# A change to a kernel

A Trainium2 kernel in raw Bass. Each change is traced through the code before it is run; then its result is given, and at the end why.

## The inputs

The reference program's inputs, by name, type and shape:

~~~text
x: float32 [8, 256, 128]
cond_1024: float32 [8, 128]
mask_BxS_ik0: int32 [8, 256]
L0_cond_norm_w: float32 [128]
L0_cond_scale_w: float32 [128, 128]
L0_cond_scale_b: float32 [128]
L0_cond_shift_w: float32 [128, 128]
L0_cond_shift_b: float32 [128]
L0_cond_qkv_w: float32 [384, 128]
L0_cond_proj_w: float32 [128, 128]
L0_cond_proj_b: float32 [128]
L0_cond_mlp_w1: float32 [1024, 128]
L0_cond_mlp_b1: float32 [1024]
L0_cond_mlp_w2: float32 [128, 512]
L0_cond_mlp_b2: float32 [128]
~~~

## The kernel

This version passes the check below. Lines that stand in the diff are not repeated here, as marked.

~~~python
from contextlib import ExitStack
import concourse.bass as bass
from concourse import mybir
F32 = mybir.dt.float32
BF16 = mybir.dt.bfloat16
I32 = mybir.dt.int32
U32 = mybir.dt.uint32
ALU = mybir.AluOpType
ACT = mybir.ActivationFunctionType
AX = mybir.AxisListType
C = 128
B, N = 8, 256
TOK = B * N
H, D = 16, 8
MLP = 4 * C
G = H // 2
CH = 512
NC = TOK // CH
BC = CH // N
KT = N // 128
VW = D + 1
EPS = 1e-6
MASKED = -float(2 ** 100)
ONES_BF16 = 0x3F803F80
RUNS = [(0, 3), (3 * D, 2), (5 * D, 1)]
ROW_MASK = 6 * D
# ... lines 27 to 32 stand in the diff
    return 2 * u + (max(u, 1) - 1) // 4
def turn_item(k):
    return min(2 * (4 * k + 5), 2 * UNITS) + k
# ... lines 36 to 42 stand in the diff
            return ctx.enter_context(nc.sbuf_tensor(name, shape, dt))
        def sem(name):
            return ctx.enter_context(nc.semaphore(name))
        x_sb = sb("x_sb", [C, TOK])
        c_sb = sb("c_sb", [C, B])
        vec = sb("vec", [C, NVEC])
        mask_sb = sb("mask_sb", [B, N], I32)
        scale_w = sb("scale_w", [C, C])
        shift_w = sb("shift_w", [C, C])
# ... lines 52 to 96 stand in the diff
        s_x = [sem(f"s_x{c}") for c in range(NC)]
        s_wa = sem("s_wa")
        s_wb = sem("s_wb")
        s_const = sem("s_const")
        s_fill = sem("s_fill")
        s_sig = sem("s_sig")
        s_cond = sem("s_cond")
        s_small = sem("s_small")
        s_tab = sem("s_tab")
        s_sq = sem("s_sq")
        s_ss = sem("s_ss")
        s_rs = sem("s_rs")
        s_inv = sem("s_inv")
# ... lines 110 to 123 stand in the diff
        s_mp = sem("s_mp")
        s_mr = [sem(f"s_mr{i}") for i in range(2)]
        s_b = sem("s_b")
        s_e = sem("s_e")
        s_pv = sem("s_pv")
        s_od = sem("s_od")
        s_ow = [sem(f"s_ow{i}") for i in range(2)]
        s_or = [sem(f"s_or{c}") for c in range(NC)]
        s_on = sem("s_on")
        s_proj = sem("s_proj")
        s_y = sem("s_y")
        s_sq2 = sem("s_sq2")
        s_ss2 = sem("s_ss2")
        s_rs2 = sem("s_rs2")
        s_xn2 = sem("s_xn2")
        s_h2 = sem("s_h2")
        s_w1 = sem("s_w1")
        s_th = sem("s_th")
        s_silu = sem("s_silu")
        s_gated = sem("s_gated")
        s_w2 = sem("s_w2")
        s_out = sem("s_out")
        s_store = sem("s_store")
        block = ctx.enter_context(nc.Block())
        def stack_row(par, r):
# ... lines 149 to 219 stand in the diff
            sp.wait_ge(s_store, 16 * NC)
        @block.gpsimd
        def _(pool):
            nc.gpsimd.memset(mean_w[:, :], 1.0 / C).then_inc(s_const, 1)
            nc.gpsimd.memset(ident[:, :], 0.0).then_inc(s_const, 1)
            nc.gpsimd.memset(eye8[:, :], 0.0).then_inc(s_const, 1)
            pool.wait_ge(s_const, 3)
            nc.gpsimd.affine_select(out=eye8[:, :], in_=eye8[:, :], compare_op=ALU.not_equal, fill=1.0, base=0,
                                    pattern=[[-1, B]], channel_multiplier=1).then_inc(s_const, 1)
            nc.gpsimd.affine_select(out=ident[:, :], in_=ident[:, :], compare_op=ALU.not_equal, fill=1.0, base=0,
                                    pattern=[[-1, C]], channel_multiplier=1).then_inc(s_const, 1)
# ... lines 231 to 267 stand in the diff
            pe.wait_ge(s_cond, 2)
            nc.tensor.matmul(bank[:, 0, 0:B], scale_w[:, :], cond[:, :], start=True, stop=True)
            nc.tensor.matmul(bank[:, 1, 0:B], shift_w[:, :], cond[:, :], start=True, stop=True).then_inc(s_small, 1)
            pe.wait_ge(s_const, 6)
            pe.wait_ge(s_tab, 5)
            nc.tensor.matmul(bank[:, 2, 0:B], ones[:, :], any_diag[:, :], start=True, stop=True).then_inc(s_small, 1)
            def mean_square(c):
                pe.wait_ge(s_sq, c + 1)
                if c >= 2:
# ... lines 277 to 290 stand in the diff
                    pe.wait_ge(s_v_out, c)
                for t in range(CH // C):
                    mm = nc.tensor.matmul(bank[:, 7, t * C:(t + 1) * C], h[:, c % 2, t * C:(t + 1) * C],
                                          qkv_w[:, 2 * C:3 * C], start=True, stop=True)
# ... lines 295 to 309 stand in the diff
                n = turn_item(k)
                pe.wait_ge(s_ad, n - 1)
# ... lines 312 to 330 stand in the diff
                b, g = divmod(2 * q, G)
                k = q // 2
                pe.wait_ge(s_e, 2 * q + 2)
                if q == 0:
                    pe.wait_ge(s_zero, 1)
                if q % 2 == 0 and k >= 2:
                    pe.wait_ge(s_od, k - 1)
                for t in range(KT):
                    for j in range(4):
                        mm = nc.tensor.matmul(bank[32 * j:32 * j + VW, 6 + k % 2, (q % 2) * N:(q % 2 + 1) * N],
                                              v_all[:, b, t, 2 * g + j, :],
# ... lines 342 to 348 stand in the diff
            pe.wait_ge(s_const, 8)
            pe.wait_ge(s_v_out, NC)
            for u in range(UNITS):
                if u + G < UNITS:
                    query_scores(u + G)
                if u % 4 == 0 and u < UNITS - 4:
                    turn_maxima(u // 4 + 1)
# ... lines 356 to 395 stand in the diff
                act.wait_ge(s_x[c], 16)
                if c >= 2:
                    act.wait_ge(s_ss, c - 1)
                nc.scalar.activation(sq[:, c % 2, :], x_sb[:, c * CH:(c + 1) * CH], ACT.Square).then_inc(s_sq, 1)
            def power(t, exponent, s, n):
                nc.scalar.activation(t, t, ACT.Ln).then_inc(s, 1)
                act.wait_ge(s, n)
# ... lines 403 to 474 stand in the diff
            dve.wait_ge(s_tab, 3)
            nc.vector.tensor_reduce(out=any_valid[:, :], in_=valid[:, :], axis=AX.X, op=ALU.max).then_inc(s_tab, 1)
            dve.wait_ge(s_tab, 4)
            nc.vector.reciprocal(sig[:, :], sig[:, :]).then_inc(s_cond, 1)
            dve.wait_ge(s_cond, 1)
            nc.vector.tensor_tensor(cond[:, :], c_sb[:, :], sig[:, :], ALU.mult).then_inc(s_cond, 1)
            dve.wait_ge(s_const, 5)
            nc.vector.tensor_scalar(any_diag[:, :], eye8[:, :], any_valid[:, :], None, ALU.mult).then_inc(s_tab, 1)
            nc.vector.tensor_scalar(valid[:, :], valid[:, :], 1.0, -MASKED, ALU.subtract, ALU.mult).then_inc(s_cond, 1)
# ... lines 484 to 490 stand in the diff
                                    ALU.add, ALU.add).then_inc(s_tab, 1)
            dve.wait_ge(s_tab, 9)
            nc.vector.tensor_scalar(gain[:, :], gain[:, :], 0.1, 10.0, ALU.max, ALU.min).then_inc(s_tab, 1)
            dve.wait_ge(s_tab, 10)
            nc.vector.tensor_scalar(gain[:, :], gain[:, :], vec[:, V_NORM:V_NORM + 1], None, ALU.mult).then_inc(s_tab, 1)
# ... lines 496 to 502 stand in the diff
                for i in range(BC):
                    b = BC * c + i
                    if c >= 2:
# ... lines 506 to 540 stand in the diff
                    dve.wait_ge(s_mp, 2 * (k - 1))
# ... lines 542 to 577 stand in the diff
            def add_out(c):
                dve.wait_ge(s_w2, c + 1)
# ... lines 580 to 595 stand in the diff
def kernel(x, cond_1024, mask_BxS_ik0, L0_cond_norm_w, L0_cond_scale_w, L0_cond_scale_b, L0_cond_shift_w,
           L0_cond_shift_b, L0_cond_qkv_w, L0_cond_proj_w, L0_cond_proj_b, L0_cond_mlp_w1, L0_cond_mlp_b1,
           L0_cond_mlp_w2, L0_cond_mlp_b2):
    import numpy as np
    import concourse.bacc as bacc
    from concourse.bass_utils import run_bass_kernel_spmd
    def turned(a):
# ... lines 603 to 609 stand in the diff
        "mask": np.ascontiguousarray(mask_BxS_ik0),
        "vecs": turned(np.concatenate(vectors, axis=0)),
        "scale_wt": turned(L0_cond_scale_w),
        "shift_wt": turned(L0_cond_shift_w),
        "qkv_wt": turned(L0_cond_qkv_w),
        "proj_wt": turned(L0_cond_proj_w),
        "w1_t": turned(L0_cond_mlp_w1),
        "w2_t": np.ascontiguousarray(w2),
    }
    nc = bacc.Bacc("TRN2", target_bir_lowering=False, num_devices=1)
    args = [nc.dram_tensor(name, a.shape, mybir.dt.from_np(a.dtype), kind="ExternalInput").ap()
            for name, a in arrays.items()]
    out_t = nc.dram_tensor("out_t", (C, TOK), F32, kind="ExternalOutput").ap()
    build(nc, *args, out_t)
    result = run_bass_kernel_spmd(nc, [arrays], core_ids=[0]).results[0]["out_t"]
    return np.ascontiguousarray(result.T).reshape(B, N, C)
~~~

## The check

Each version is built for the chip and then run in the instruction-level simulator with its race detector on. The run must end, and the outputs must be finite and agree with the reference within bounds. A version can fail by a data race, a semaphore race, a deadlock, NaN or inf, wrong values, a read of memory that it has not written, or a refusal by the build. The simulator fills memory that was never written with NaN and refuses most reads of bytes that still belong to an earlier tile.

## Change 1, to the kernel above

~~~diff
--- before.py
+++ after.py
@@ -27,6 +27,8 @@
 ROW_MAX = ROW_MASK + 1
 HALVES = 2 * B
 UNITS = B * G
+MT = MLP // C
+LATE = 4
 V_NORM, V_SCALE_B, V_SHIFT_B, V_PROJ_B, V_B2, V_B1 = 0, 1, 2, 3, 4, 5
 NVEC = V_B1 + 2 * MLP // C
 def unit_item(u):
@@ -36,7 +38,7 @@
 def build(nc, x_t, c_t, mask, vecs, scale_wt, shift_wt, qkv_wt, proj_wt, w1_t, w2_t, out_t):
     q_parts = nc.dram_tensor("q_parts", [H, 3, D, TOK], BF16).ap()
     k_parts = nc.dram_tensor("k_parts", [H, 3, D, TOK], BF16).ap()
-    o_rows = nc.dram_tensor("o_rows", [B, H, VW, N], F32).ap()
+    o_rows = nc.dram_tensor("o_rows", [B, H, 32, N], F32).ap()
     ctx = ExitStack()
     with ctx:
         def sb(name, shape, dt=F32):
@@ -52,45 +54,44 @@
         qkv_w = sb("qkv_w", [C, 3 * C])
         proj_w = sb("proj_w", [C, C])
         w1 = sb("w1", [C, 2 * MLP])
-        w2 = sb("w2", [C, MLP // C, C])
+        w2 = sb("w2", [C, MT, C])
         mean_w = sb("mean_w", [C, C])
         ones = sb("ones", [B, C])
         ident = sb("ident", [C, C], BF16)
         eye8 = sb("eye8", [B, B])
-        ones_row = sb("ones_row", [1, G * N], BF16)
+        ones_row = sb("ones_row", [1, CH], BF16)
         sig = sb("sig", [C, B])
         cond = sb("cond", [C, B])
         gain = sb("gain", [C, B])
         shift = sb("shift", [C, B])
-        half_b1 = sb("half_b1", [C, MLP // C])
+        half_b1 = sb("half_b1", [C, MT])
         valid = sb("valid", [B, N])
         any_valid = sb("any_valid", [B, 1])
         any_diag = sb("any_diag", [B, B])
         mask_add = sb("mask_add", [B, N], BF16)
-        q_scale = sb("q_scale", [C, B])
+        any_all = sb("any_all", [C, B])
         sq = sb("sq", [C, 2, CH])
-        rs = sb("rs", [C, 2, CH])
+        rs = sb("rs", [C, NC, CH])
         xn = sb("xn", [C, 2, CH])
         h = sb("h", [C, 2, CH])
-        qk = sb("qk", [C, 2, 2, CH])
+        o_den = sb("o_den", [C, NC, CH])
         rest = sb("rest", [C, 2, 2, CH])
         parts = sb("parts", [C, 2, 2, 3, CH], BF16)
         v_all = sb("v_all", [C, B, KT, H, VW])
-        k_stack = sb("k_stack", [C, B, G, N], BF16)
-        q_stack = [sb(f"q_stack{p}", [C, B, G, N], BF16) for p in range(2)]
-        neg_max = sb("neg_max", [C, 2, G, KT])
-        max_parts = sb("max_parts", [C, 2, KT, 2, G], BF16)
+        k_stack = sb("k_stack", [C, NC, G, CH], BF16)
+        q_stack = [sb(f"q_stack{p}", [C, NC, G, CH], BF16) for p in range(2)]
+        neg_max = sb("neg_max", [C, 2, KT, 2, G // 2])
+        max_parts = sb("max_parts", [C, 2, KT, 2, 2, G // 2], BF16)
         max_rows = sb("max_rows", [2 * G, 2, N], BF16)
         p_exp = sb("p_exp", [C, 4, 2, KT, N])
         o_sb = sb("o_sb", [C, 2, CH])
         o_num = sb("o_num", [C, NC, CH])
-        o_den = qk.rearrange("p c i t -> p (c i) t")
         y = rest.rearrange("p c i t -> p (c i) t")
         sq2, rs2 = sq, parts.rearrange("p c i j t -> p (c i j t)").bitcast(F32)[:, 0:NC * CH].rearrange("p (c t) -> p c t", c=NC)
-        after_attention = p_exp.rearrange("p u r t q -> p (u r t q)").rearrange("p (s t) -> p s t", t=CH)
-        h2 = after_attention[:, 0:NC, :]
-        x1_half, th, silu = qk[:, 0, :, :], qk[:, 1, :, :], xn
-        gated = after_attention[:, NC:NC + 3, :]
+        free = k_stack[:, 0:NC - 1, :, :].rearrange("p c g t -> p (c g t)").bitcast(F32)\
+                                         .rearrange("p (s t) -> p s t", t=CH)
+        xn2 = h2 = free[:, 0:NC, :]
+        x1_half, th, gated, silu = free[:, 4:6, :], free[:, 6:8, :], free[:, 8:11, :], xn
         out_sb = o_num
         bank = ctx.enter_context(nc.psum_tensor("bank", [C, 8, CH], F32))
         s_in = sem("s_in")
@@ -110,14 +111,16 @@
         s_inv2 = sem("s_inv2")
         s_rec = sem("s_rec")
         s_xn = sem("s_xn")
+        s_mid = sem("s_mid")
         s_h = sem("s_h")
         s_qk = sem("s_qk")
         s_v = sem("s_v")
-        s_qk_out = sem("s_qk_out")
+        s_part0 = [sem("s_part0_q"), sem("s_part0_k")]
+        s_rest = [sem("s_rest_q"), sem("s_rest_k")]
         s_v_out = sem("s_v_out")
         s_split = [sem("s_split_q"), sem("s_split_k")]
         s_pw = [sem(f"s_pw{i}") for i in range(2)]
-        s_stack = [sem(f"s_stack{b}") for b in range(B)]
+        s_stack = [sem(f"s_stack{c}") for c in range(NC)]
         s_zero = sem("s_zero")
         s_a = sem("s_a")
         s_ad = sem("s_ad")
@@ -149,71 +152,54 @@
             return 64 * par + r
         @block.sync
         def _(sp):
+            sp.dma_start(x_sb[:, 0:CH], x_t[:, 0:CH]).then_inc(s_x[0], 16)
             sp.dma_start(c_sb[:, :], c_t).then_inc(s_in, 16)
             sp.dma_start(vec[:, :], vecs).then_inc(s_in, 16)
             sp.dma_start(mask_sb[:, :], mask).then_inc(s_in, 16)
-            sp.dma_start(x_sb[:, 0:CH], x_t[:, 0:CH]).then_inc(s_x[0], 16)
+            sp.dma_start(x_sb[:, CH:2 * CH], x_t[:, CH:2 * CH]).then_inc(s_x[1], 16)
             sp.dma_start(scale_w[:, :], scale_wt).then_inc(s_wa, 16)
             sp.dma_start(shift_w[:, :], shift_wt).then_inc(s_wa, 16)
             sp.dma_start(qkv_w[:, :], qkv_wt).then_inc(s_wa, 16)
-            for c in range(1, NC):
+            for c in range(2, NC):
                 sp.dma_start(x_sb[:, c * CH:(c + 1) * CH], x_t[:, c * CH:(c + 1) * CH]).then_inc(s_x[c], 16)
             sp.dma_start(proj_w[:, :], proj_wt).then_inc(s_wb, 16)
             sp.dma_start(w1[:, :], w1_t).then_inc(s_wb, 16)
             sp.dma_start(w2[:, :, :], w2_t).then_inc(s_wb, 16)
             for c in range(NC):
-                for i, (scratch, s) in enumerate(((q_parts, s_split[0]), (k_parts, s_split[1]))):
-                    sp.wait_ge(s, 4 * (c + 1))
+                for i, scratch in enumerate((q_parts, k_parts)):
+                    sp.wait_ge(s_split[i], 2 * (c + 1))
                     for j in range(3):
                         sp.dma_start(scratch[:, j, :, c * CH:(c + 1) * CH],
                                      parts[:, c % 2, i, j, :]).then_inc(s_pw[c % 2], 16)
                 sp.wait_ge(s_pw[c % 2], 96 * (c // 2 + 1))
                 if c == 0:
                     sp.wait_ge(s_tab, 6)
-                for b in range(BC * c, BC * c + BC):
-                    sp.wait_ge(s_fill, 3 * (b + 1))
-                    for par in range(2):
-                        for first, n in RUNS:
-                            for stack, scratch, j in ((k_stack, k_parts, 3 - n), (q_stack[par], q_parts, 0)):
-                                rows = scratch.rearrange("(g r) j d t -> r (j d) g t", r=2)
-                                sp.dma_start(stack[stack_row(par, first):stack_row(par, first + n * D), b, :, :],
-                                             rows[par, j * D:(j + n) * D, :, b * N:(b + 1) * N]).then_inc(s_stack[b], 16)
-                        r = stack_row(par, ROW_MASK)
-                        sp.dma_start(k_stack[r:r + 1, b, :, :],
-                                     mask_add[b:b + 1, :].unsqueeze(1).to_broadcast([1, G, N])).then_inc(s_stack[b], 16)
-                        sp.dma_start(q_stack[par][r:r + 1, b, :, :],
-                                     ones_row[:, :].rearrange("a (g t) -> a g t", g=G)).then_inc(s_stack[b], 16)
-            def rows_of_maxima(k):
-                b, half = divmod(k, 2)
-                sp.wait_ge(s_ad, turn_item(k) + 1)
-                for j in range(2):
-                    for par in range(2):
-                        r = stack_row(par, ROW_MAX + j)
-                        sp.dma_start(q_stack[par][r:r + 1, b, 4 * half:4 * half + 4, :],
-                                     max_rows[8 * j + 4 * par:8 * j + 4 * par + 4, k % 2, :]).then_inc(s_mr[k % 2], 16)
-            def store_rows(k):
+                sp.wait_ge(s_fill, 3 * (c + 1))
+                for par in range(2):
+                    for first, n in RUNS:
+                        for stack, scratch, j in ((k_stack, k_parts, 3 - n), (q_stack[par], q_parts, 0)):
+                            rows = scratch.rearrange("(g r) j d t -> r (j d) g t", r=2)
+                            sp.dma_start(stack[stack_row(par, first):stack_row(par, first + n * D), c, :, :],
+                                         rows[par, j * D:(j + n) * D, :, c * CH:(c + 1) * CH]).then_inc(s_stack[c], 16)
+                    r = stack_row(par, ROW_MASK)
+                    for i in range(BC):
+                        b = BC * c + i
+                        sp.dma_start(k_stack[r:r + 1, c, :, i * N:(i + 1) * N],
+                                     mask_add[b:b + 1, :].unsqueeze(1).to_broadcast([1, G, N])).then_inc(s_stack[c], 16)
+                    sp.dma_start(q_stack[par][r:r + 1, c, :, :],
+                                 ones_row[:, :].unsqueeze(1).to_broadcast([1, G, CH])).then_inc(s_stack[c], 16)
+            for k in range(HALVES):
                 b, half = divmod(k, 2)
                 sp.wait_ge(s_od, k + 1)
-                for j in range(4):
-                    dst = o_rows[b, 8 * half:8 * half + 8, :, :].rearrange("(q j) r t -> j r q t", j=4)
-                    sp.dma_start(dst[j], o_sb[32 * j:32 * j + VW, k % 2, :].rearrange("r (q t) -> r q t", q=2))\
-                      .then_inc(s_ow[k % 2], 16)
-            def load_channels(b):
-                for i in range(2):
-                    sp.wait_ge(s_ow[i], 64 * (b + 1))
-                c, at = divmod(b, BC)
-                sp.dma_start(o_num[:, c, at * N:(at + 1) * N], o_rows[b, :, 0:D, :]).then_inc(s_or[c], 16)
-                for i in range(H):
-                    sp.dma_start(o_den[D * i:D * (i + 1), c, at * N:(at + 1) * N],
-                                 o_rows[b, i, D:D + 1, :].to_broadcast([D, N])).then_inc(s_or[c], 16)
-            rows_of_maxima(0)
-            rows_of_maxima(1)
-            for k in range(HALVES):
-                if k + 2 < HALVES:
-                    rows_of_maxima(k + 2)
-                store_rows(k)
-                if k % 2:
-                    load_channels(k // 2)
+                dst = o_rows[b, 8 * half:8 * half + 8, :, :].rearrange("(q j) r t -> (j r) q t", j=4)
+                sp.dma_start(dst, o_sb[:, k % 2, :].rearrange("r (q t) -> r q t", q=2)).then_inc(s_ow[k % 2], 16)
+                if half:
+                    for i in range(2):
+                        sp.wait_ge(s_ow[i], 16 * (b + 1))
+                    c, at = divmod(b, BC)
+                    sp.dma_start(o_num[:, c, at * N:(at + 1) * N], o_rows[b, :, 0:D, :]).then_inc(s_or[c], 16)
+                    sp.dma_start(o_den[:, c, at * N:(at + 1) * N],
+                                 o_rows[b, :, D:D + 1, :].to_broadcast([H, D, N])).then_inc(s_or[c], 16)
             for c in range(NC):
                 sp.wait_ge(s_out, c + 1)
                 sp.dma_start(out_t[:, c * CH:(c + 1) * CH], out_sb[:, c, :]).then_inc(s_store, 16)
@@ -231,37 +217,34 @@
             nc.gpsimd.memset(ones[:, :], 1.0).then_inc(s_const, 1)
             nc.gpsimd.memset(ones_row[:, :], 1.0).then_inc(s_const, 1)
             nc.gpsimd.memset(v_all[:, :, :, :, D:VW], 1.0).then_inc(s_const, 1)
-            def fill(b):
-                words = [t[:, b, :, :].rearrange("p g t -> p (g t)").bitcast(U32) for t in (k_stack, *q_stack)]
-                nc.gpsimd.memset(words[0], ONES_BF16).then_inc(s_fill, 1)
-                nc.gpsimd.memset(words[1], 0).then_inc(s_fill, 1)
-                nc.gpsimd.memset(words[2], 0).then_inc(s_fill, 1)
+            def fill(c):
+                for stack, word in ((k_stack, ONES_BF16), (q_stack[0], 0), (q_stack[1], 0)):
+                    nc.gpsimd.memset(stack[:, c, :, :].rearrange("p g t -> p (g t)").bitcast(U32), word)\
+                      .then_inc(s_fill, 1)
+            def last_part(c):
+                pool.wait_ge(s_mid, c + 1)
+                nc.gpsimd.tensor_tensor(parts[:, c % 2, 1, 0, :], rest[:, c % 2, 1, :], parts[:, c % 2, 1, 1, :],
+                                        ALU.subtract).then_inc(s_split[1], 2)
             fill(0)
             for c in range(NC):
-                for b in range(BC * c, BC * c + BC):
-                    at = (b % BC) * N
-                    pool.wait_ge(s_xn, b + 1)
-                    if c >= 2:
-                        pool.wait_ge(s_v, c - 1)
-                    nc.gpsimd.tensor_scalar(h[:, c % 2, at:at + N], xn[:, c % 2, at:at + N], shift[:, b:b + 1], None,
-                                            ALU.add).then_inc(s_h, 1)
-                for b in range(BC * c + 1, min(BC * c + 1 + BC, B)):
-                    fill(b)
+                last_part(c)
+                if c + 1 < NC:
+                    fill(c + 1)
             for k in range(HALVES):
                 pool.wait_ge(s_ad, unit_item(4 * k + 3) + 2)
                 if k >= 2:
                     pool.wait_ge(s_a, turn_item(k - 2) + 1)
-                neg = neg_max[:, k % 2, :, :].rearrange("p g q -> p q g")
-                nc.gpsimd.tensor_copy(max_parts[:, k % 2, :, 0, :], neg).then_inc(s_mp, 1)
+                neg = neg_max[:, k % 2, :, :, :]
+                nc.gpsimd.tensor_copy(max_parts[:, k % 2, :, :, 0, :], neg).then_inc(s_mp, 1)
                 pool.wait_ge(s_mp, 2 * k + 1)
-                nc.gpsimd.tensor_tensor(max_parts[:, k % 2, :, 1, :], neg, max_parts[:, k % 2, :, 0, :],
+                nc.gpsimd.tensor_tensor(max_parts[:, k % 2, :, :, 1, :], neg, max_parts[:, k % 2, :, :, 0, :],
                                         ALU.subtract).then_inc(s_mp, 1)
-            for c in range(NC):
-                for b in range(BC * c, BC * c + BC):
-                    at = (b % BC) * N
-                    pool.wait_ge(s_xn2, b + 1)
-                    nc.gpsimd.tensor_scalar(h2[:, c, at:at + N], h2[:, c, at:at + N], shift[:, b:b + 1], None,
-                                            ALU.add).then_inc(s_h2, 1)
+                pool.wait_ge(s_ad, turn_item(k) + 1)
+                c, at = divmod(k // 2, BC)
+                for par in range(2):
+                    r = stack_row(par, ROW_MAX)
+                    pool.dma_start(q_stack[par][r:r + 2, c, 4 * (k % 2):4 * (k % 2) + 4, at * N:(at + 1) * N],
+                                   max_rows[8 * par:8 * par + 8, k % 2, :]).then_inc(s_mr[k % 2], 16)
         @block.tensor
         def _(pe):
             pe.wait_ge(s_wa, 48)
@@ -277,14 +260,11 @@
                     pe.wait_ge(s_rs, c - 1)
                 nc.tensor.matmul(bank[:, 3 + c % 2, :], mean_w[:, :], sq[:, c % 2, :],
                                  start=True, stop=True).then_inc(s_ss, 1)
-            mean_square(0)
-            for c in range(NC):
-                if c + 1 < NC:
-                    mean_square(c + 1)
+            def qkv(c):
                 pe.wait_ge(s_h, BC * (c + 1))
                 for i in range(2):
                     if c >= 1:
-                        pe.wait_ge(s_qk_out, 3 * (c - 1) + (2, 3)[i])
+                        pe.wait_ge(s_rest[i], (BC, 1)[i] * c)
                     nc.tensor.matmul(bank[:, 5 + i, :], qkv_w[:, i * C:(i + 1) * C], h[:, c % 2, :],
                                      start=True, stop=True).then_inc(s_qk, 1)
                 if c >= 1:
@@ -295,15 +275,17 @@
                 mm.then_inc(s_v, 1)
             def query_scores(u):
                 b, g = divmod(u, G)
-                if g == 0:
-                    pe.wait_ge(s_stack[b], 16 * 16)
+                c, at = b // BC, (b % BC) * N
+                if u % (BC * G) == 0:
+                    pe.wait_ge(s_stack[c], 16 * 18)
                 for par in range(2):
                     n = unit_item(u) + par
                     if n >= 2:
                         pe.wait_ge(s_ad, n - 1)
                     for t in range(KT):
                         mm = nc.tensor.matmul(bank[:, n % 2, t * N:(t + 1) * N],
-                                              q_stack[par][:, b, g, t * 128:(t + 1) * 128], k_stack[:, b, g, :],
+                                              q_stack[par][:, c, g, at + t * 128:at + (t + 1) * 128],
+                                              k_stack[:, c, g, at:at + N],
                                               start=True, stop=True)
                     mm.then_inc(s_a, 1)
             def turn_maxima(k):
@@ -312,19 +294,22 @@
                 pe.wait_ge(s_mp, 2 * (k + 1))
                 for t in range(KT):
                     mm = nc.tensor.transpose(bank[0:2 * G, n % 2, t * 64:(t + 1) * 64].bitcast(BF16),
-                                             max_parts[:, k % 2, t, :, :].rearrange("p j g -> p (j g)"), ident[:, :])
+                                             max_parts[:, k % 2, t, :, :, :].rearrange("p r j g -> p (r j g)"),
+                                             ident[:, :])
                 mm.then_inc(s_a, 1)
             def key_scores(u):
                 b, g = divmod(u, G)
+                c, at = b // BC, (b % BC) * N
                 if g % 4 == 0:
                     k = u // 4
-                    pe.wait_ge(s_mr[k % 2], 64 * (k // 2 + 1))
+                    pe.wait_ge(s_mr[k % 2], 32 * (k // 2 + 1))
                 if u >= 2:
                     pe.wait_ge(s_e, u - 1)
                 for t in range(KT):
                     for par in range(2):
                         mm = nc.tensor.matmul(bank[:, 2 + 2 * (u % 2) + par, t * N:(t + 1) * N],
-                                              k_stack[:, b, g, t * 128:(t + 1) * 128], q_stack[par][:, b, g, :],
+                                              k_stack[:, c, g, at + t * 128:at + (t + 1) * 128],
+                                              q_stack[par][:, c, g, at:at + N],
                                               start=True, stop=True)
                 mm.then_inc(s_b, 1)
             def p_times_v(q):
@@ -342,7 +327,57 @@
                                               p_exp[:, (2 * q + j // 2) % 4, j % 2, t, :],
                                               start=(t == 0), stop=(t == KT - 1), tile_position=(0, 32 * j))
                 mm.then_inc(s_pv, 1)
-            for u in range(G):
+            def project(c):
+                pe.wait_ge(s_on, c + 1)
+                if c == 0:
+                    pe.wait_ge(s_wb, 48)
+                if c == 2:
+                    pe.wait_ge(s_y, 1)
+                if c == 3:
+                    pe.wait_ge(s_rs2, 2)
+                nc.tensor.matmul(bank[:, c % 2 if c < 3 else 0, :], proj_w[:, :], o_num[:, c, :],
+                                 start=True, stop=True).then_inc(s_proj, 1)
+            def mean_square_2(c):
+                pe.wait_ge(s_sq2, c + 1)
+                if c < 2:
+                    pe.wait_ge(s_y, c + 2)
+                else:
+                    pe.wait_ge(s_rs2, 2 * c - 3)
+                nc.tensor.matmul(bank[:, (c + 1) % 2 if c < 3 else 1, :], mean_w[:, :], sq2[:, c % 2, :],
+                                 start=True, stop=True).then_inc(s_ss2, 1)
+            def mlp_in(n):
+                c, m = divmod(n, MT)
+                if m == 0:
+                    pe.wait_ge(s_h2, BC * (c + 1))
+                if n < 2:
+                    pe.wait_ge(s_e, UNITS)
+                else:
+                    pe.wait_ge(s_gated, n - 1)
+                for i in range(2):
+                    nc.tensor.matmul(bank[:, 2 + 2 * (n % 2) + i, :], w1[:, i * MLP + m * C:i * MLP + (m + 1) * C],
+                                     h2[:, c, :], start=True, stop=True).then_inc(s_w1, 1)
+            def mlp_out(n):
+                c, m = divmod(n, MT)
+                pe.wait_ge(s_gated, n + 1)
+                if n == 0:
+                    pe.wait_ge(s_od, HALVES)
+                if m == 0 and c >= 2:
+                    pe.wait_ge(s_out, c - 1)
+                mm = nc.tensor.matmul(bank[:, 6 + c % 2, :], w2[:, m, :], gated[:, n % 3, :],
+                                      start=(m == 0), stop=(m == MT - 1))
+                if m == MT - 1:
+                    mm.then_inc(s_w2, 1)
+            mean_square(0)
+            mean_square(1)
+            mean_square(2)
+            qkv(0)
+            mean_square(3)
+            qkv(1)
+            qkv(2)
+            for u in range(4):
+                query_scores(u)
+            qkv(3)
+            for u in range(4, G):
                 query_scores(u)
                 if u == 4:
                     turn_maxima(0)
@@ -356,40 +391,23 @@
                 key_scores(u)
                 if u % 2 == 0 and u >= 2:
                     p_times_v(u // 2 - 1)
+                if UNITS - G <= u < UNITS - G + 3:
+                    project(u - (UNITS - G))
+                if UNITS - G + 3 <= u < UNITS - G + 6:
+                    mean_square_2(u - (UNITS - G) - 3)
             p_times_v(UNITS // 2 - 1)
-            pe.wait_ge(s_wb, 48)
-            for c in range(NC):
-                pe.wait_ge(s_on, c + 1)
-                nc.tensor.matmul(bank[:, c, :], proj_w[:, :], o_num[:, c, :], start=True, stop=True).then_inc(s_proj, 1)
-            for c in range(NC):
-                pe.wait_ge(s_sq2, c + 1)
-                nc.tensor.matmul(bank[:, 4 + c, :], mean_w[:, :], sq2[:, c % 2, :],
-                                 start=True, stop=True).then_inc(s_ss2, 1)
-            def mlp_out(n):
-                c, m = divmod(n, MLP // C)
-                pe.wait_ge(s_gated, n + 1)
-                if m == 0 and c >= 2:
-                    pe.wait_ge(s_out, c - 1)
-                mm = nc.tensor.matmul(bank[:, 6 + c % 2, :], w2[:, m, :], gated[:, n % 3, :],
-                                      start=(m == 0), stop=(m == MLP // C - 1))
-                if m == MLP // C - 1:
-                    mm.then_inc(s_w2, 1)
-            pe.wait_ge(s_rs2, NC)
-            for n in range(NC * MLP // C):
-                c, m = divmod(n, MLP // C)
-                if m == 0:
-                    pe.wait_ge(s_h2, BC * (c + 1))
-                if n >= 3:
-                    pe.wait_ge(s_gated, n - 2)
-                nc.tensor.matmul(bank[:, 2 * (n % 3), :], w1[:, m * C:(m + 1) * C], h2[:, c, :],
-                                 start=True, stop=True).then_inc(s_w1, 1)
-                nc.tensor.matmul(bank[:, 2 * (n % 3) + 1, :], w1[:, MLP + m * C:MLP + (m + 1) * C], h2[:, c, :],
-                                 start=True, stop=True).then_inc(s_w1, 1)
+            for n in range(NC * MT):
+                mlp_in(n)
                 if n >= 1:
                     mlp_out(n - 1)
-            mlp_out(NC * MLP // C - 1)
+                if n == LATE:
+                    project(NC - 1)
+                if n == LATE + 2:
+                    mean_square_2(NC - 1)
+            mlp_out(NC * MT - 1)
         @block.scalar
         def _(act):
+            nc.scalar.preload_act_table_set("natural_log_exp_and_others")
             act.wait_ge(s_in, 48)
             nc.scalar.activation(sig[:, :], c_sb[:, :], ACT.Exp, scale=-1.0).then_inc(s_sig, 1)
             def square(c):
@@ -403,72 +421,112 @@
                 nc.scalar.activation(t, t, ACT.Exp, scale=exponent).then_inc(s, 1)
             def inverse_norm(c):
                 act.wait_ge(s_rs, c + 1)
-                power(rs[:, c % 2, :], -0.5, s_inv, 2 * c + 1)
-            square(0)
-            square(1)
-            inverse_norm(0)
-            inverse_norm(1)
-            act.wait_ge(s_tab, 7)
-            for c in range(NC):
+                power(rs[:, c, :], -0.5, s_inv, 2 * c + 1)
+            def shifted(c):
+                for b in range(BC * c, BC * c + BC):
+                    at = (b % BC) * N
+                    act.wait_ge(s_xn, b + 1)
+                    if c >= 2:
+                        act.wait_ge(s_v, c - 1)
+                    nc.scalar.activation(h[:, c % 2, at:at + N], xn[:, c % 2, at:at + N], ACT.Identity,
+                                         bias=shift[:, b:b + 1]).then_inc(s_h, 1)
+            def first_parts(c):
+                if c >= 2:
+                    act.wait_ge(s_pw[c % 2], 96 * (c // 2))
                 act.wait_ge(s_qk, 2 * c + 1)
-                if c >= 2:
-                    act.wait_ge(s_split[0], 4 * (c - 1))
                 for i in range(BC):
-                    nc.scalar.activation(qk[:, c % 2, 0, i * N:(i + 1) * N], bank[:, 5, i * N:(i + 1) * N], ACT.Copy,
-                                         scale=q_scale[:, BC * c + i:BC * c + i + 1]).then_inc(s_qk_out, 1)
+                    nc.scalar.activation(parts[:, c % 2, 0, 0, i * N:(i + 1) * N], bank[:, 5, i * N:(i + 1) * N],
+                                         ACT.Copy, scale=any_all[:, BC * c + i:BC * c + i + 1]).then_inc(s_part0[0], 1)
                 act.wait_ge(s_qk, 2 * c + 2)
-                if c >= 2:
-                    act.wait_ge(s_split[1], 4 * (c - 1))
-                nc.scalar.activation(qk[:, c % 2, 1, :], bank[:, 6, :], ACT.Copy).then_inc(s_qk_out, 1)
+                nc.scalar.activation(parts[:, c % 2, 1, 2, :], bank[:, 6, :], ACT.Copy).then_inc(s_part0[1], 1)
+            def values(c):
                 act.wait_ge(s_v, c + 1)
                 nc.scalar.activation(v_all[:, BC * c:BC * (c + 1), :, :, 0:D],
                                      bank[:, 7, :].rearrange("p (b t h d) -> p b t h d", b=BC, t=KT, h=H),
                                      ACT.Copy).then_inc(s_v_out, 1)
-                if c + 2 < NC:
-                    square(c + 2)
-                    inverse_norm(c + 2)
+            square(0)
+            square(1)
+            inverse_norm(0)
+            square(2)
+            act.wait_ge(s_tab, 9)
+            shifted(0)
+            inverse_norm(1)
+            square(3)
+            shifted(1)
+            first_parts(0)
+            values(0)
+            inverse_norm(2)
+            shifted(2)
+            first_parts(1)
+            values(1)
+            inverse_norm(3)
+            shifted(3)
+            for c in range(2, NC):
+                first_parts(c)
+                values(c)
             def drain_output(k):
                 act.wait_ge(s_pv, 2 * k + 2)
                 if k >= 2:
-                    act.wait_ge(s_ow[k % 2], 64 * (k // 2))
+                    act.wait_ge(s_ow[k % 2], 16 * (k // 2))
                 nc.scalar.activation(o_sb[:, k % 2, :], bank[:, 6 + k % 2, :], ACT.Copy).then_inc(s_od, 1)
             def inverse_sum(c):
-                act.wait_ge(s_or[c], 16 * BC * (H + 1))
+                act.wait_ge(s_or[c], 32 * BC)
                 power(o_den[:, c, :], -1.0, s_rec, 2 * c + 1)
+            def square_2(c):
+                act.wait_ge(s_y, c + 1)
+                if c >= 2:
+                    act.wait_ge(s_ss2, c - 1)
+                nc.scalar.activation(sq2[:, c % 2, :], y[:, c, :], ACT.Square).then_inc(s_sq2, 1)
+            def inverse_norm_2(c):
+                act.wait_ge(s_rs2, c + 1)
+                power(rs2[:, c, :], -0.5, s_inv2, 2 * c + 1)
+            def shifted_2(c):
+                for b in range(BC * c, BC * c + BC):
+                    at = (b % BC) * N
+                    act.wait_ge(s_xn2, b + 1)
+                    nc.scalar.activation(h2[:, c, at:at + N], xn2[:, c, at:at + N], ACT.Identity,
+                                         bias=shift[:, b:b + 1]).then_inc(s_h2, 1)
             for u in range(UNITS):
                 act.wait_ge(s_b, u + 1)
                 if u >= 4:
                     act.wait_ge(s_pv, u // 2 - 1)
                 nc.scalar.activation(p_exp[:, u % 4, :, :, :],
                                      bank[:, 2 + 2 * (u % 2):4 + 2 * (u % 2), :].rearrange("p r (t q) -> p r t q", t=KT),
-                                     ACT.Exp).then_inc(s_e, 1)
+                                     ACT.Exp, scale=D ** -0.5).then_inc(s_e, 1)
                 if u % 4 == 1 and u >= 5:
                     drain_output(u // 4 - 1)
                 if u % 16 == 12 and u >= 16:
                     inverse_sum(u // 16 - 1)
+                if UNITS - 5 <= u < UNITS - 2:
+                    square_2(u - (UNITS - 5))
+                if u == UNITS - 1:
+                    inverse_norm_2(0)
             drain_output(HALVES - 1)
-            inverse_sum(NC - 1)
-            for c in range(NC):
-                act.wait_ge(s_y, c + 1)
-                if c >= 2:
-                    act.wait_ge(s_ss2, c - 1)
-                nc.scalar.activation(sq2[:, c % 2, :], y[:, c, :], ACT.Square).then_inc(s_sq2, 1)
-            for c in range(NC):
-                act.wait_ge(s_rs2, c + 1)
-                power(rs2[:, c, :], -0.5, s_inv2, 2 * c + 1)
-            for n in range(NC * MLP // C):
-                m = n % (MLP // C)
+            shifted_2(0)
+            for c in range(1, NC - 1):
+                inverse_norm_2(c)
+                shifted_2(c)
+            for n in range(NC * MT):
+                m = n % MT
                 act.wait_ge(s_w1, 2 * n + 1)
                 if n >= 2:
                     act.wait_ge(s_silu, n - 1)
-                nc.scalar.activation(x1_half[:, n % 2, :], bank[:, 2 * (n % 3), :], ACT.Identity,
+                nc.scalar.activation(x1_half[:, n % 2, :], bank[:, 2 + 2 * (n % 2), :], ACT.Identity,
                                      bias=half_b1[:, m:m + 1], scale=0.5).then_inc(s_th, 1)
-                nc.scalar.activation(th[:, n % 2, :], bank[:, 2 * (n % 3), :], ACT.Tanh,
+                nc.scalar.activation(th[:, n % 2, :], bank[:, 2 + 2 * (n % 2), :], ACT.Tanh,
                                      bias=half_b1[:, m:m + 1], scale=0.5).then_inc(s_th, 1)
+                if n == LATE - 1:
+                    inverse_sum(NC - 1)
+                if n == LATE + 1:
+                    square_2(NC - 1)
+                if n == LATE + 3:
+                    inverse_norm_2(NC - 1)
+                if n == LATE + 4:
+                    shifted_2(NC - 1)
         @block.vector
         def _(dve):
             dve.wait_ge(s_in, 48)
-            nc.vector.tensor_scalar(half_b1[:, :], vec[:, V_B1:V_B1 + MLP // C], 0.5, None, ALU.mult).then_inc(s_tab, 1)
+            nc.vector.tensor_scalar(half_b1[:, :], vec[:, V_B1:V_B1 + MT], 0.5, None, ALU.mult).then_inc(s_tab, 1)
             nc.vector.tensor_scalar(valid[:, :], mask_sb[:, :], 0.0, None, ALU.not_equal).then_inc(s_tab, 1)
             dve.wait_ge(s_sig, 1)
             nc.vector.tensor_scalar(sig[:, :], sig[:, :], 1.0, None, ALU.add).then_inc(s_tab, 1)
@@ -484,7 +542,7 @@
             dve.wait_ge(s_cond, 3)
             nc.vector.tensor_scalar(mask_add[:, :], valid[:, :], any_valid[:, :], None, ALU.mult).then_inc(s_tab, 1)
             dve.wait_ge(s_small, 2)
-            nc.vector.tensor_scalar(q_scale[:, :], bank[:, 2, 0:B], D ** -0.5, None, ALU.mult).then_inc(s_tab, 1)
+            nc.vector.tensor_copy(any_all[:, :], bank[:, 2, 0:B]).then_inc(s_tab, 1)
             nc.vector.tensor_scalar(shift[:, :], bank[:, 1, 0:B], vec[:, V_SHIFT_B:V_SHIFT_B + 1], None,
                                     ALU.add).then_inc(s_tab, 1)
             nc.vector.tensor_scalar(gain[:, :], bank[:, 0, 0:B], vec[:, V_SCALE_B:V_SCALE_B + 1], 1.0,
@@ -496,7 +554,7 @@
             dve.wait_ge(s_tab, 11)
             def guard(c):
                 dve.wait_ge(s_ss, c + 1)
-                nc.vector.tensor_scalar(rs[:, c % 2, :], bank[:, 3 + c % 2, :], EPS * EPS, None,
+                nc.vector.tensor_scalar(rs[:, c, :], bank[:, 3 + c % 2, :], EPS * EPS, None,
                                         ALU.max).then_inc(s_rs, 1)
             def norm(c):
                 dve.wait_ge(s_inv, 2 * c + 2)
@@ -506,35 +564,27 @@
                         dve.wait_ge(s_h, b - 3)
                     nc.vector.scalar_tensor_tensor(out=xn[:, c % 2, i * N:(i + 1) * N],
                                                    in0=x_sb[:, b * N:(b + 1) * N], scalar=gain[:, b:b + 1],
-                                                   in1=rs[:, c % 2, i * N:(i + 1) * N],
+                                                   in1=rs[:, c, i * N:(i + 1) * N],
                                                    op0=ALU.mult, op1=ALU.mult).then_inc(s_xn, 1)
-            def split(c, i):
-                dve.wait_ge(s_qk_out, 3 * c + 2 + i)
+            def split(c):
+                q_part, k_part, rest_q, rest_k = parts[:, c % 2, 0, :, :], parts[:, c % 2, 1, :, :], *(
+                    rest[:, c % 2, i, :] for i in range(2))
                 if c >= 2:
-                    dve.wait_ge(s_pw[c % 2], 96 * (c // 2))
-                src, r = qk[:, c % 2, i, :], rest[:, c % 2, i, :]
-                part = [parts[:, c % 2, i, (2 - j if i else j), :] for j in range(3)]
-                s, done = s_split[i], 4 * c
-                nc.vector.tensor_copy(part[0], src).then_inc(s, 1)
-                dve.wait_ge(s, done + 1)
-                nc.vector.tensor_tensor(r, src, part[0], ALU.subtract).then_inc(s, 1)
-                dve.wait_ge(s, done + 2)
-                nc.vector.tensor_copy(part[1], r).then_inc(s, 1)
-                dve.wait_ge(s, done + 3)
-                nc.vector.tensor_tensor(part[2], r, part[1], ALU.subtract).then_inc(s, 1)
-            guard(0)
-            guard(1)
-            norm(0)
-            for c in range(NC):
-                if c + 1 < NC:
-                    norm(c + 1)
-                if c + 2 < NC:
-                    guard(c + 2)
-                for i in range(2):
-                    split(c, i)
-            dve.wait_ge(s_qk_out, 3 * NC)
-            dve.wait_ge(s_v_out, NC)
-            nc.vector.memset(bank[:, 6:8, :], 0.0).then_inc(s_zero, 1)
+                    dve.wait_ge(s_split[1], 2 * (c - 1))
+                for i in range(BC):
+                    at = slice(i * N, (i + 1) * N)
+                    dve.wait_ge(s_part0[0], BC * c + i + 1)
+                    nc.vector.scalar_tensor_tensor(out=rest_q[:, at], in0=bank[:, 5, at],
+                                                   scalar=any_all[:, BC * c + i:BC * c + i + 1], in1=q_part[:, 0, at],
+                                                   op0=ALU.mult, op1=ALU.subtract).then_inc(s_rest[0], 1)
+                dve.wait_ge(s_part0[1], c + 1)
+                nc.vector.tensor_tensor(rest_k, bank[:, 6, :], k_part[:, 2, :], ALU.subtract).then_inc(s_rest[1], 1)
+                dve.wait_ge(s_rest[0], BC * (c + 1))
+                nc.vector.tensor_copy(q_part[:, 1, :], rest_q).then_inc(s_split[0], 1)
+                dve.wait_ge(s_rest[1], c + 1)
+                nc.vector.tensor_copy(k_part[:, 1, :], rest_k).then_inc(s_mid, 1)
+                dve.wait_ge(s_split[0], 2 * c + 1)
+                nc.vector.tensor_tensor(q_part[:, 2, :], rest_q, q_part[:, 1, :], ALU.subtract).then_inc(s_split[0], 1)
             def maxima(u):
                 k, g = divmod(u, 4)
                 if g == 0 and k >= 2:
@@ -542,36 +592,33 @@
                 for par in range(2):
                     n = unit_item(u) + par
                     dve.wait_ge(s_a, n + 1)
-                    nc.vector.tensor_reduce(out=neg_max[:, k % 2, 4 * par + g, :],
+                    nc.vector.tensor_reduce(out=neg_max[:, k % 2, :, par, g],
                                             in_=bank[:, n % 2, :].rearrange("p (t k) -> p t k", t=KT),
                                             axis=AX.X, op=ALU.max, negate=True).then_inc(s_ad, 1)
             def turned(k):
                 n = turn_item(k)
                 dve.wait_ge(s_a, n + 1)
                 if k >= 2:
-                    dve.wait_ge(s_mr[k % 2], 64 * (k // 2))
+                    dve.wait_ge(s_mr[k % 2], 32 * (k // 2))
                 nc.vector.tensor_copy(max_rows[:, k % 2, :],
                                       bank[0:2 * G, n % 2, 0:2 * 64].bitcast(BF16)).then_inc(s_ad, 1)
-            for u in range(UNITS):
-                maxima(u)
-                if u % 4 == 0 and u >= 4:
-                    turned(u // 4 - 1)
-            turned(HALVES - 1)
-            for c in range(NC):
+            def over_sum(c):
                 dve.wait_ge(s_rec, 2 * c + 2)
                 nc.vector.tensor_tensor(o_num[:, c, :], o_num[:, c, :], o_den[:, c, :], ALU.mult).then_inc(s_on, 1)
-            for c in range(NC):
+            def residual(c):
                 dve.wait_ge(s_proj, c + 1)
-                nc.vector.scalar_tensor_tensor(out=y[:, c, :], in0=bank[:, c, :], scalar=vec[:, V_PROJ_B:V_PROJ_B + 1],
+                nc.vector.scalar_tensor_tensor(out=y[:, c, :], in0=bank[:, c % 2 if c < 3 else 0, :],
+                                               scalar=vec[:, V_PROJ_B:V_PROJ_B + 1],
                                                in1=x_sb[:, c * CH:(c + 1) * CH], op0=ALU.add, op1=ALU.add).then_inc(s_y, 1)
-            for c in range(NC):
+            def guard_2(c):
                 dve.wait_ge(s_ss2, c + 1)
-                nc.vector.tensor_scalar(rs2[:, c, :], bank[:, 4 + c, :], EPS * EPS, None, ALU.max).then_inc(s_rs2, 1)
-            for c in range(NC):
+                nc.vector.tensor_scalar(rs2[:, c, :], bank[:, (c + 1) % 2 if c < 3 else 1, :], EPS * EPS, None,
+                                        ALU.max).then_inc(s_rs2, 1)
+            def norm_2(c):
                 dve.wait_ge(s_inv2, 2 * c + 2)
                 for i in range(BC):
                     b = BC * c + i
-                    nc.vector.scalar_tensor_tensor(out=h2[:, c, i * N:(i + 1) * N],
+                    nc.vector.scalar_tensor_tensor(out=xn2[:, c, i * N:(i + 1) * N],
                                                    in0=y[:, c, i * N:(i + 1) * N], scalar=gain[:, b:b + 1],
                                                    in1=rs2[:, c, i * N:(i + 1) * N],
                                                    op0=ALU.mult, op1=ALU.mult).then_inc(s_xn2, 1)
@@ -580,16 +627,53 @@
                 nc.vector.scalar_tensor_tensor(out=out_sb[:, c, :], in0=bank[:, 6 + c % 2, :],
                                                scalar=vec[:, V_B2:V_B2 + 1], in1=y[:, c, :],
                                                op0=ALU.add, op1=ALU.add).then_inc(s_out, 1)
-            for n in range(NC * MLP // C):
-                c, m = divmod(n, MLP // C)
+            guard(0)
+            guard(1)
+            norm(0)
+            guard(2)
+            norm(1)
+            split(0)
+            guard(3)
+            norm(2)
+            split(1)
+            norm(3)
+            split(2)
+            for u in range(4):
+                maxima(u)
+            split(3)
+            dve.wait_ge(s_v_out, NC)
+            nc.vector.memset(bank[:, 6:8, :], 0.0).then_inc(s_zero, 1)
+            for u in range(4, UNITS):
+                maxima(u)
+                if u % 4 == 0:
+                    turned(u // 4 - 1)
+                if u % 16 == 15 and u >= 31:
+                    over_sum(u // 16 - 1)
+            turned(HALVES - 1)
+            for c in range(3):
+                residual(c)
+            for c in range(3):
+                guard_2(c)
+            for c in range(3):
+                norm_2(c)
+            for n in range(NC * MT):
+                c, m = divmod(n, MT)
                 dve.wait_ge(s_th, 2 * n + 2)
                 nc.vector.scalar_tensor_tensor(out=silu[:, n % 2, :], in0=th[:, n % 2, :], scalar=1.0,
                                                in1=x1_half[:, n % 2, :], op0=ALU.add, op1=ALU.mult).then_inc(s_silu, 1)
                 dve.wait_ge(s_silu, n + 1)
                 dve.wait_ge(s_w1, 2 * n + 2)
-                b1 = vec[:, V_B1 + MLP // C + m:V_B1 + MLP // C + m + 1]
-                nc.vector.scalar_tensor_tensor(out=gated[:, n % 3, :], in0=bank[:, 2 * (n % 3) + 1, :], scalar=b1,
+                b1 = vec[:, V_B1 + MT + m:V_B1 + MT + m + 1]
+                nc.vector.scalar_tensor_tensor(out=gated[:, n % 3, :], in0=bank[:, 3 + 2 * (n % 2), :], scalar=b1,
                                                in1=silu[:, n % 2, :], op0=ALU.add, op1=ALU.mult).then_inc(s_gated, 1)
+                if n == LATE - 1:
+                    over_sum(NC - 1)
+                if n == LATE:
+                    residual(NC - 1)
+                if n == LATE + 2:
+                    guard_2(NC - 1)
+                if n == LATE + 3:
+                    norm_2(NC - 1)
                 if m == 0 and c >= 1:
                     add_out(c - 1)
             add_out(NC - 1)
@@ -603,7 +687,7 @@
         return np.ascontiguousarray(np.asarray(a).T)
     vectors = [np.asarray(v).reshape(-1, C) for v in
                (L0_cond_norm_w, L0_cond_scale_b, L0_cond_shift_b, L0_cond_proj_b, L0_cond_mlp_b2, L0_cond_mlp_b1)]
-    w2 = np.asarray(L0_cond_mlp_w2).T.reshape(MLP // C, C, C).transpose(1, 0, 2)
+    w2 = np.asarray(L0_cond_mlp_w2).T.reshape(MT, C, C).transpose(1, 0, 2)
     arrays = {
         "x_t": turned(np.asarray(x).reshape(TOK, C)),
         "c_t": turned(cond_1024),
~~~

### Trace

1. Hunks in order.
 - Constants `MT`=4 and `LATE`=4. `o_rows` goes from VW to 32 rows per head.
 - SBUF: `rs` and `o_den` have NC slots, `ones_row` is CH wide, and the stacks are indexed by chunk. `qk` is gone. `neg_max` and `max_parts` are reshaped, and `free` aliases `k_stack` chunks 0..2.
 - Semaphores: `s_mid`, `s_part0`, `s_rest` are new; `s_stack` is per chunk; `s_qk_out` is gone.
 - SP: loads reordered, 18 stack DMAs per chunk, one store per half, one denominator load per batch.
 - Pool: `last_part` and `fill(c)`, maxima DMAs moved here, shifts removed.
 - PE: chunked indices; `project` and `mean_square_2` of chunks 0..2 moved into the attention loop; `mlp_in` on banks 2..5.
 - ACT: shifts, first parts of q and k, late-stage work interleaved.
 - DVE: new `split`; `over_sum` inside the maxima loop; the last chunk runs inside the MLP loop.
 - Host: `MT` in the w2 reshape only.

2. Space, in bytes per partition.
 - Inputs and weights: 8192+32+64+1024+512+512+1536+512+4096+2048 = 18528.
 - Constants and small tables: 512+512+256+32+1024+128+32+1024+32+32+512+32 = 4128, giving 22656.
 - sq 4096, rs 8192, xn 4096, h 4096, o_den 8192, rest 8192, parts 12288, v_all 9216 give 81024.
 - Stacks 98304, neg_max and max_parts 256, max_rows 1024, p_exp 16384, o_sb 4096, o_num 8192 give 209280.
 - About 208 KiB, or 212992, is usable, so it fits. `free` has 3*8*512*2/2048 = 12 slots and uses 11.

3. Stack count: 3 runs * 2 stacks * 2 parities = 12, masks 2*2 = 4, ones 2, total 18. This matches `16 * 18`. `s_pw` gets 6 DMAs, 96. `s_mr` gets two DMAs per k, 32. `s_or[c]` gets two per batch, 32*BC. All agree.

4. k split: are all three parts written before SP sends them? Part 2 comes from ACT (`s_part0[1]`), part 1 from DVE (`s_mid`), part 0 from Pool after `pool.wait_ge(s_mid, c + 1)`, which adds 2 to `s_split[1]`. SP waits for 2*(c+1), so the chain is complete. The add of 2 on a compute instruction departs from the usual step of 1. Whether the builder objects is not settled by the printed lines.

5. Bank 5: ACT runs `first_parts` with i=0 and then i=1 with no wait between them, while DVE needs only `s_part0[0] >= BC * c + i + 1`. DVE may read columns 0..255 while ACT reads 256..511 of the same bank. The Trainium skill's PSUM page says reads against reads in one bank and quadrant collide on hardware. Both are reads, so no byte is changed; whether the race detector flags this pair is open. It remains a possible B.

6. Startup order for a cycle:
 - ACT's `square(2)` needs `s_ss` 1, and `shifted(0)` needs `norm(0)`.
 - PE's `qkv(1)` needs `s_rest[0]` 2 from `split(0)`, which needs `first_parts(0)`, which needs `qkv(0)`.
 - `first_parts(3)` needs `qkv(3)`, behind `query_scores(0..3)`. Those need only `s_stack[0]` and `maxima(0..2)`, placed before `split(3)`.
 - No cycle here.

7. Turned maxima: the columns are `r j g`, so row 8*par+4*j+g goes to stack row ROW_MAX+j, slot g. The Pool DMA sends `max_rows[8 * par:8 * par + 8]` to two rows by four slots. The order is right. Pool iteration k waits for `s_ad >= turn_item(k) + 1`, the increment of DVE's `turned(k)`.

8. DVE loop, first trips: u=4 runs `maxima(4)` then `turned(0)`. Items are 8 and 9 for unit 4, and 10 for turn 0. u=8 gives items 17 and 18, then turn 1 is 19. These agree with the formulas.

9. Middle trip, the first `over_sum`. At u=31 the line `if u % 16 == 15 and u >= 31: over_sum(u // 16 - 1)` runs `over_sum(0)`, which starts with `dve.wait_ge(s_rec, 2 * c + 2)`, so `s_rec >= 2`. Can that be met while DVE stands there?
 - `s_rec` is raised only by `inverse_sum`. ACT calls `inverse_sum(0)` at u=28 (28 % 16 == 12), after that trip's exp, which waits `act.wait_ge(s_b, u + 1)`, so `s_b >= 29`.
 - `s_b` rises once per `key_scores`, so 29 needs `key_scores(28)`.
 - For u=28, g=4 and k=7. The wait is `pe.wait_ge(s_mr[k % 2], 32 * (k // 2 + 1))`, so `s_mr[1] >= 128`. Pool iterations 1, 3, 5 give 96; the last 32 come from iteration 7.
 - Pool iteration 7 sends its DMAs only after `s_ad >= turn_item(7) + 1`. `turn_item(7)` = min(66, 128) + 7 = 73, so it needs 74.
 - After `maxima(31)`, unit_item(31) = 62 + 7 = 69, so items 69 and 70 are done and `s_ad` is 71. The remaining three are `maxima(32)` (items 71 and 72) and `turned(7)` (item 73). Both stand in DVE's trip u=32, behind `over_sum(0)`.

10. Is there another way out? `turned(7)` is issued only at u=32 through `turned(u // 4 - 1)`, and only DVE raises `s_ad`. DVE cannot go past a wait on its own stream. The cycle is DVE `over_sum(0)` → ACT `inverse_sum(0)` → PE `key_scores(28)` → Pool maxima DMA 7 → DVE `turned(7)`. It does not depend on timing. The removed form did every division after `turned(HALVES - 1)`, where no such edge existed.

11. Remaining places. The same pattern recurs at u=47 (needing unit 44, `turned(11)` at 48) and at u=63 (needing unit 60, `turned(15)` after the loop). `project(1)` at u=57 writes bank 1, where transpose 15 (item 143) lands. Its wait `s_on >= 2` does not cover `turned(15)`'s read, so there is a possible overwrite there, but the run never gets that far.

12. Weighing: the startup passes apart from the bank 5 read pair, a possible conflict only if reads count, and the increment of 2, a possible refusal. The hang at DVE u=31 is certain on every schedule, with `s_ad` at 71 and `s_rec` at 0. The forecast is a deadlock during attention in batch 3.

Verdict before the run: it deadlocks (chance of passing: 2 in 100).

### Result

The version failed with a data race.

~~~text
PsumBankConflict: PSUM bank conflict (core 0): DVE READ(bank) and the earlier Activation READ(bank) both use PSUM bank 5, partitions 0-31, and nothing orders them: the earlier instruction is Activation instruction #15 and engine DVE is only synchronized with Activation instructions through #14.
Prior Instruction I-1701 : ACT Activation out=[dt.bfloat16@parts_set+256:[[6144, 128], [1, 256]]] in=[dt.float32@bank_set+2816:[[4096, 128], [1, 256]], 0, dt.float32@any_all_set+1:[[8, 128], [1, 1]], 0] func=ActivationFunctionType.Copy  update:S[s_part0_q]++1
Current Instruction I-2143 : DVE TensorScalarPtr wait:S[s_part0_q]>=1 out=[dt.float32@rest_set:[[2048, 128], [1, 256]]] in=[dt.float32@bank_set+2560:[[4096, 128], [1, 256]], dt.float32@any_all_set:[[8, 128], [1, 1]], dt.bfloat16@parts_set:[[6144, 128], [1, 256]]] op0=AluOpType.mult reverse0=False op1=AluOpType.subtract reverse1=False apply_transpose=False is_tensor_scalar_addr=False is_scalar_tensor_tensor=True is_tensor_tensor_scan=False negate_second_output=False  update:S[s_rest_q]++1
~~~

## Trying a fix

Step 5 found it: DVE's `rest_q` read, released at `s_part0_q` >= 1, shares bank 5 with Activation #15, the read of columns 256 onward. DVE must await both. Behind it wait step 9's hang, another at `project(2)`, and step 11's bank 1 overwrite; the patch mends these too.

~~~diff
--- before.py
+++ after.py
@@ -332,4 +332,6 @@
                 if c == 0:
                     pe.wait_ge(s_wb, 48)
+                if c == 1:
+                    pe.wait_ge(s_ad, turn_item(HALVES - 1) + 1)
                 if c == 2:
                     pe.wait_ge(s_y, 1)
@@ -392,6 +394,8 @@
                 if u % 2 == 0 and u >= 2:
                     p_times_v(u // 2 - 1)
-                if UNITS - G <= u < UNITS - G + 3:
+                if UNITS - G <= u < UNITS - G + 2:
                     project(u - (UNITS - G))
+                if u == UNITS - 4:
+                    project(2)
                 if UNITS - G + 3 <= u < UNITS - G + 6:
                     mean_square_2(u - (UNITS - G) - 3)
@@ -572,7 +576,7 @@
                 if c >= 2:
                     dve.wait_ge(s_split[1], 2 * (c - 1))
+                dve.wait_ge(s_part0[0], BC * (c + 1))
                 for i in range(BC):
                     at = slice(i * N, (i + 1) * N)
-                    dve.wait_ge(s_part0[0], BC * c + i + 1)
                     nc.vector.scalar_tensor_tensor(out=rest_q[:, at], in0=bank[:, 5, at],
                                                    scalar=any_all[:, BC * c + i:BC * c + i + 1], in1=q_part[:, 0, at],
@@ -648,9 +652,11 @@
                 if u % 4 == 0:
                     turned(u // 4 - 1)
-                if u % 16 == 15 and u >= 31:
-                    over_sum(u // 16 - 1)
+                if u % 16 == 7 and u >= 39:
+                    over_sum(u // 16 - 2)
             turned(HALVES - 1)
-            for c in range(3):
+            for c in range(2):
                 residual(c)
+            over_sum(2)
+            residual(2)
             for c in range(3):
                 guard_2(c)
~~~

Both ACT reads of bank 5 now precede DVE's. `over_sum(0)` and `over_sum(1)` at u=39 and u=55 follow the maxima that ACT's trips 28 and 44 need. `project(2)` follows `key_scores(60)`, which `inverse_sum(2)` needs; two residuals precede `over_sum(2)`, so ACT's squares are fed. `s_ad` reaches 144 before bank 1 is reused. No count or space changes. The risk is a late race or cycle the first fault hid; a pass is likelier than not. Chance of passing: 80 in 100.

The patched version passed the check.

The run confirms that the patched version passes the check; it was not run on a chip. Holding DVE until both ACT pieces are read cures the bank 5 conflict and gives up the overlap of DVE's first half with ACT's second. The later divisions, `project(2)` at u=60 and the `s_ad` wait rest on the code, since no run tested any of them alone. The change's interleaving otherwise stays.

## Why change 1 failed

The deciding rule is in the Trainium skill's PSUM page: two engines may not access one bank and quadrant at the same time, reads against reads included. Before the change ACT alone read banks 5 and 6 of the q and k results, and DVE split the copies in `qk`, in SBUF.

The hangs have their own rule: a wait can never be met if the increment it needs depends on work that its own engine issues later. Besides the cycle of step 9, PE's `project(2)` at u=58 waits for `s_on` of 3, which needs `inverse_sum(2)` in ACT's trip 60, and that needs `key_scores(60)`, later in PE's own stream.

A chip would be harmed whenever the two reads overlap: the skill page reports error 1004 on every such pairing it measured, with colliding reads mostly returning wrong data.

The trace in hindsight. Step 5 found the exact pair, cited the rule that reads collide, then left it open because "no byte is changed". Step 12 demoted it to "a possible conflict only if reads count". The cited page had already settled that, and the printed waits show no order between the two reads. Startup also comes long before u=31, so this fault is met first.

The cycle of step 9 recounts correctly: `s_ad` 71 against 74, and `s_mr[1]` 96 against 128. It is a second fault by the code, which no run reached. The trace missed the cycle at `project(2)`. It also missed one between ACT and DVE: `square_2(0)` in ACT's trip 59 needs `residual(0)`, which DVE issues after `over_sum(2)`, and that division needs `inverse_sum(2)` in ACT's trip 60. The patched version breaks this one by issuing two residuals before `over_sum(2)`.

Step 11's unordered bank 1 write in `project(1)` is also real by the code and was not run. The patched version closes it by waiting for `s_ad` of 144.

Step 4's doubt about the increment of 2 was unfounded: the build accepted it.

To carry over. When a change lets a second engine access a PSUM bank that another engine accesses in pieces, check that every piece in the same bank and quadrant is ordered before or after the second engine's access, not just the piece with the columns it needs. Rank faults by when the run meets them, and after finding one cycle, trace the other engines' moved waits too.
